# A change to a kernel

A Trainium2 kernel in Tile. Each change is traced through the code before it is run; then its result is given, and at the end why.

## The inputs

From the reference program:

~~~python
kernel_name = 'mk_xattn_seq_d1_seqx_r2_f32fa6'
~~~

The reference program's inputs, by name, type and shape:

~~~text
x: float32 [2, 2048, 640]
ctx_768: float32 [2, 128, 384]
L0_xattn_Wq: float32 [640, 640]
L0_xattn_Wk: float32 [384, 640]
L0_xattn_Wv: float32 [384, 640]
L0_xattn_Wq_ca: float32 [4, 640]
L0_xattn_Wk_ca: float32 [384, 640]
L0_xattn_Wv_ca: float32 [384, 640]
L0_xattn_Wout: float32 [640, 640]
L0_xattn_b_out: float32 [640]
~~~

## The kernel

This version passes the check below. Parts that the changes do not touch are left out, as marked.

~~~python
from contextlib import ExitStack
import concourse.bass as bass
import concourse.tile as tile
from concourse import mybir
from concourse.masks import make_identity
from concourse._compat import with_exitstack
F32 = mybir.dt.float32
F32R = mybir.dt.float32r
AF = mybir.ActivationFunctionType
ALU = mybir.AluOpType
AX = mybir.AxisListType
P = 128
HEADS = 8
T = 4
# ... lines 15 to 19 left out
        self.at = [0.0] * n
# ... lines 21 to 28 left out
class Do:
    def __init__(self, engine, fn, after=None, needs=(), frees=(), marks=(), rank=None, mode=None):
        self.engines = (engine,) if isinstance(engine, str) else engine
        self.fn, self.after, self.needs, self.frees = fn, after, needs, frees
        self.marks, self.rank, self.slots, self.value, self.mode = marks, rank, [], None, mode
# ... lines 34 to 38 left out
        self.gen, self.rank, self.key, self.more, self.last = gen, rank, key, more, Event()
class Desk:
# ... lines 41 to 78 left out
        self.tc, self.nc, self.now, self.spent, self.mode = tc, tc.nc, 0.0, 0.0, None
# ... lines 80 to 90 left out
        task.last.t = self.now
        self.go_on(task, None)
    def go_on(self, task, value):
# ... lines 94 to 101 left out
        op.task, op.at = task, Event()
        op.wait = [task.last] if op.after is None else [self.event(k) for k in op.after]
        op.order = task.rank if op.rank is None else op.rank
        task.last = op.at
# ... lines 106 to 143 left out
        self.now, self.spent, self.landed, self.engine = t, 0.0, None, engine
# ... lines 145 to 150 left out
        op.at.t = end
# ... lines 152 to 156 left out
    def pin(self, ins):
        self.tc.keep_in_program_order(ins)
    def _mode(self, rows, cols):
        mode = tuple(32 if n <= 32 else 64 if n <= 64 else 128 for n in (rows, cols))
        if mode != self.mode or self.idle:
            self.spent += self.START.get(mode, 0.0)
            self.spent += self.DRAIN.get((self.mode, mode), self.DRAINS.get(self.mode, 0.1))
        self.mode, self.idle = mode, False
    def matmul(self, out, lhsT, rhs, **kw):
        self.pin(self.nc.tensor.matmul(out, lhsT, rhs, **kw))
        n = 1
        for size in rhs.shape[1:]:
            n *= size
        self._mode(*lhsT.shape)
        at_once = (P // self.mode[0]) * (P // self.mode[1])
        one = lhsT.dtype == F32R
        self.spent += self.slow() * (1 if one else 2) * max(n / 1.2, 107) / 1e3 / at_once
    def transpose(self, out, in_, ident):
        self.pin(self.nc.tensor.transpose(out, in_, ident))
        self._mode(P, P)
        self.spent += self.slow() * 0.115
    def slow(self):
        return 2 if self.now < self.COLD else 1
    def __getattr__(self, name):
        side, _, what = name.partition("_")
        engine = {"v": self.nc.vector, "a": self.nc.scalar, "g": self.nc.gpsimd}[side]
        base, each = {"v": (0.06, 1.04), "a": (0.13, 0.77), "g": (0.1, 2.1)}[side]
        base += self.MORE.get(name, 0.0)
        def call(*args, **kw):
            self.pin(getattr(engine, what)(*args, **kw))
            most = 0
            for a in (*args, *kw.values()):
                if hasattr(a, "shape") and len(a.shape) > 1:
                    n = 1
                    for size in a.shape[1:]:
                        n *= size
                    most = max(most, n)
            self.spent += base + each * most * (0.5 if what == "memset" else 1) / 1e3
        return call
    def copy(self, dst, src):
        if self.engine == "ACT":
            self.a_copy(dst, src)
        else:
            self.v_tensor_copy(dst, src)
    def dma(self, out, in_, us, issue=0.45, more=2.8):
        self.pin(self.nc.sync.dma_start(out, in_))
        self.spent += issue
        self.channel = max(self.channel, self.now + self.spent) + us
        self.landed = self.channel + more
@with_exitstack
def kernel_body(
# ... lines 208 to 211 left out
    Wq: bass.AP,
# ... lines 213 to 220 left out
):
    nc = tc.nc
    B, S, H = x.shape
    NTOK, CAD = enc.shape[1], enc.shape[2]
    NK = NTOK - T
    D = H // HEADS
    NCH = H // P
# ... lines 228 to 230 left out
    HALF = H // 2
    SCALE = float(D) ** -0.5
    NUM, DEN = CAD - 1, S - 1
    T1 = T - 1
    Y = HEADS * T1
    D2 = 2 * D
    R = D2 - P
    G = 32
    ONE = Y + T
    MAX = 4 * T
    VH = 2 * R
    VR = D - VH
    UNITS = B * NST // 2
    FAST, SPARE, IDLE = 2, 0, 14
    N2 = 3 * G + 2 * B * T
    MB = 4e-6 * P
    desk = Desk(tc)
    matmul, transpose, copy, dma = desk.matmul, desk.transpose, desk.copy, desk.dma
    EITHER = ("ACT", "DVE")
    const = ctx.enter_context(tc.tile_pool(name="const", bufs=1))
    xrow = ctx.enter_context(tc.tile_pool(name="xrow", bufs=1))
    xqp = ctx.enter_context(tc.tile_pool(name="xqp", bufs=1))
    hbm = ctx.enter_context(tc.tile_pool(name="hbm", bufs=1, space=bass.MemoryType.DRAM))
# ... lines 254 to 258 left out
    eas, es, ebs, pTs, sums = Room(2), Room(2), Room(1), Room(0), Room(0)
# ... lines 260 to 266 left out
    def slot(i, name, shape):
        return xqp.tile(shape, F32, tag=f"x{i}", name=name)
    def q_slot(i, name):
        return xqp.tile([P, 4, 512], F32, tag=f"q{i}", name=name)
    ident = const.tile([P, P], F32, name="ident")
    make_identity(nc, ident)
# ... lines 273 to 281 left out
    band(quarter, [[-R, 4]], R)
    ones4 = const.tile([P, 4], F32, name="ones4")
    band(ones4, [[-G, 4]], 1, -ONE)
    ones = const.tile([P, 1], F32, name="ones")
    side2 = const.tile([P, 2], F32, name="side2")
    band(side2, [[-VH, 2]], VH)
    eighth = const.tile([P, HEADS], F32, name="eighth")
    band(eighth, [[-VR, HEADS]], VR)
    fourth = const.tile([P, 4], F32, name="fourth")
    nc.gpsimd.tensor_tensor(fourth, eighth[:, :4], eighth[:, 4:], ALU.add)
    in_group = const.tile([P, 4], F32, name="in_group")
    nc.gpsimd.tensor_tensor(in_group[:, :3], eighth[:, 1:4], eighth[:, 4:7], ALU.add)
    nc.gpsimd.tensor_tensor(in_group[:, 3:], eighth[:, :1], eighth[:, 7:], ALU.add)
    place = {0: (0, 0), 1: (0, 1), 2: (0, 2), 7: (0, 3), 3: (1, 0), 4: (1, 1), 5: (1, 2), 6: (1, 3)}
    s2f = const.tile([P, NCC, HEADS, T], F32, name="s2f")
    nc.gpsimd.memset(s2f, 0.0)
    wq_sb = const.tile([P, NCH, H], F32, tag="wq", name="wq_sb")
    wq4 = const.tile([P, NCH, P], F32, name="wq4")
    wout_sb = const.tile([P, NCH, H], F32, name="wout_sb")
    wyz = const.tile([P, B, 4, G], F32, name="wyz")
    wyz4 = const.tile([P, B, 4, G], F32, name="wyz4")
    nc.gpsimd.memset(wyz, 0.0)
    nc.gpsimd.memset(wyz4, 0.0)
    kmain = const.tile([P, B, 4, NK], F32, name="kmain")
    krest = const.tile([P, 4, B, NK], F32R, name="krest")
    vpad = [const.tile([P, HEADS, VH + 2 * VR], F32, name=f"vpad_{b}") for b in range(B)]
    y_sb = const.tile([P, NSB, 4, 2, 4, G], F32, name="y_sb")
    w2_sb = const.tile([N2 + 1, H], F32, name="w2_sb")
# ... lines 310 to 314 left out
    sp = sp_stack.enter_context(tc.tile_pool(name="setup", bufs=1))
    ctx_sb = sp.tile([NTOK, B, CAD], F32, name="ctx_sb")
    wqca_sb = sp.tile([T, H], F32, name="wqca_sb")
    ctxT = sp.tile([P, NCC, B, NTOK], F32, name="ctxT")
    caT = sp.tile([P, NCC, G], F32, name="caT")
    cadT = sp.tile([P, NCC, G], F32, name="cadT")
    blk = {n: sp.tile([P, 2, 4, G], F32, name=f"blk_{n}") for n in ("k", "v")}
    for t in (caT, cadT, blk["k"], blk["v"]):
        nc.gpsimd.memset(t, 0.0)
    wqcaT = sp.tile([P, NCH, T], F32, name="wqcaT")
    low, bands_of = {}, []
    for name, bands in (
        ("z", (([[-2 * T, 2], [-G, 4]], T, -T, 1.0), ([[-G, 4]], 2, -MAX, 2.0))),
        ("c", (([[-G, 4]], 2 * T, -2 * T, 1.0), ([[-G, 4]], 1, -MAX - 1, 1.0))),
# ... lines 329 to 336 left out
    def load_ca(b):
        desk.g_memset(ca0, 0.0)
        for row in range(0, P, T):
            if row % G < MAX:
                desk.g_dma_start(ca0[row : row + T, :], enc[b, NK:, :])
        desk.landed = desk.now + desk.spent + 3.0
    def halves_of(to, whole, name, **kw):
        yield Do("ACT", lambda: desk.a_copy(to, whole))
        yield Do(
            "DVE",
            lambda: desk.v_scalar_tensor_tensor(to, to, low[name], whole, ALU.mult, ALU.subtract),
            **kw,
        )
    wide_rows = four_rows(xrow.tile([P, 4, H], F32, tag="xr", name="first_rows"))
    row_of = []
    w_c, xt, q_of, rows_of = {}, {}, {}, {}
    def load_w(name, w, **kw):
        def go(at):
            w_c[name] = sp.tile([P, NCC, H], F32, tag=f"w{at[0]}", name=f"w_{name}")
            dma(w_c[name], w.rearrange("(c p) n -> p c n", p=P), 3.5)
            return at[0]
        return Do("SP", go, needs=[(weights, 1)], marks=[("w", name)], **kw)
    def first_loads():
        def whole(at):
            t = xrow.tile([P, 4 * H], F32, tag="xz", name="xz")
            rows_of[0] = t.rearrange("p (k n) -> p k n", k=4)
        yield Do("NONE", whole, [], needs=[(staging, 1)])
        for k in range(4):
            yield Do(
                "SP", lambda k=k: dma(rows_of[0][:, k], x[0, k * P : (k + 1) * P, :], (0.3, 0.9, 1.4, 1.1)[k], more=2.3), [],
                marks=[("xrows", k)],
            )
        for c in range(4):
            yield Do(
                "SP", lambda c=c: dma(wq_sb[:, c, :], Wq[D2 * c + VR : D2 * c + VR + P, :], 0.8), [],
                marks=[("wq", c)],
            )
            if c == 0:
                yield Do("SP", lambda: dma(wqca_sb, Wq_ca, 0.1), [], marks=["wqca"])
                yield Do("SP", lambda: dma(ctx_sb, enc.rearrange("b t c -> t b c"), 1.0), [], marks=["ctx"])
        def last():
            dma(wq_sb[:VR, 4, :], Wq[H - VR :, :], 0.15)
            dma(wq_sb[VR:R, 4, :], Wq[:VR, :], 0.15)
            for g in range(1, 4):
                dma(wq_sb[R * g : R * (g + 1), 4, :], Wq[D2 * g - VR : D2 * g + VR, :], 0.3)
        yield Do("SP", last, [], marks=[("wq", 4)])
        kca = yield load_w("kca", Wk_ca, after=[])
        room_of["kca"] = kca.value
        k = yield load_w("k", Wk, after=[])
        room_of["k"] = k.value
    room_of = {}
    def columns(t, last):
        pairs = t.rearrange("p n (g d) -> p n g d", g=4)
        rest = last.rearrange("p n (j g d) -> p n j g d", g=4, j=2)
        desk.v_tensor_copy(rest[:, :, 0], pairs[:, :, :, :VR])
        desk.v_tensor_copy(rest[:, :, 1], pairs[:, :, :, VR + P :])
    def column(t, last):
        return lambda i, c: t[:, i, D2 * c + VR : D2 * c + VR + P] if c < 4 else last[:, i, :]
    wq_of = column(wq_sb, wq4)
    def between(to, t):
        most = to[:, R:].rearrange("p (g d) -> p g d", g=3)
        desk.v_tensor_copy(most, t[:, D2 - VR : H - VR].rearrange("p (g d) -> p g d", g=3)[:, :, :R])
        desk.v_tensor_copy(to[:, :VR], t[:, H - VR :])
        desk.v_tensor_copy(to[:, VR:R], t[:, :VR])
    def evacuate(dst, src, at=None, **kw):
        return Do(EITHER, lambda: copy(dst, src), frees=[(banks, at)] if at is not None else [], **kw)
    def masks():
        def sums():
            desk.v_tensor_reduce(ones, ones4, AX.X, ALU.add)
            for name, n, m, factor, axis in bands_of:
                if n == 0:
                    desk.v_tensor_reduce(low[name], m, axis, ALU.add)
                else:
                    r = const.tile([P, 1], F32, name=f"sum_{name}")
                    desk.v_tensor_reduce(r, m, AX.X, ALU.add)
                    desk.v_scalar_tensor_tensor(low[name], r, factor, low[name], ALU.mult, ALU.add)
        yield Do("DVE", sums, ["ctx"], rank=0)
    def idle_work():
# ... lines 415 to 417 left out
        to, at = op.value
        for n in range(IDLE):
            def product():
                matmul(to[:, :P], zeros, zeros, start=True, stop=True)
            yield Do("PE", product, [] if n else [op.at], frees=[(banks, at)] if n == IDLE - 1 else [])
    def context():
        for cc in range(NCC):
            def turn(at, cc=cc):
                pt = bank(at[0], f"pt_ctx_{cc}")
                for b in range(B):
                    transpose(
                        pt[:, b * NTOK : (b + 1) * NTOK], ctx_sb[:, b, cc * P : (cc + 1) * P], ident
                    )
                return pt
# ... lines 432 to 438 left out
        def of_ca():
            desk.v_tensor_copy(caT[:, :, : B * T].rearrange("p c (b t) -> p c b t", b=B), ca)
# ... lines 441 to 445 left out
    def x_first():
        op = yield Do("NONE", lambda at: wide_rows[at[0]], [], needs=[(first_rows, 1)])
        at, last = op.slots[0][0], op.value[:, : 4 * P].rearrange("p (k s) -> p k s", k=4)
# ... lines 449 to 451 left out
        xt[0, 0] = op.value, op.slots[0][0]
        flat = op.value.rearrange("p k c s -> p (k c s)")
        for k in range(4):
            yield Fork(one(Do(
                "DVE",
                lambda k=k: between(last[:, k, :], rows_of[0][:, k, :]),
                [("xrows", k)], marks=[("xlast", k)], rank=1,
            )), 1)
        for n0 in range(0, 4 * NCH, 4):
            def turn(s, n0=n0):
                pt = bank(s[0], f"pt_x_{n0}")
                for n in range(n0, n0 + 4):
                    k, c = divmod(n, NCH)
                    src = rows_of[0][:, k, D2 * c + VR : D2 * c + VR + P] if c < 4 else last[:, k, :]
                    transpose(pt[:, n % 4 * P : (n % 4 + 1) * P], src, ident)
                return pt
            op = yield Do("PE", turn, [("xlast", (n0 + 3) // NCH)], needs=[(banks, 1)])
            end = n0 + 4 == 4 * NCH
            yield Fork(
                one(evacuate(
                    flat[:, n0 * P : (n0 + 4) * P], op.value, op.slots[0][0], after=[op.at],
                    marks=[("xpart", n0 // 4)],
                )), 1,
            )
        yield Do(
            "NONE", lambda: None, [("xpart", n) for n in range(NCH)],
            frees=[(first_rows, at), (staging, 0)], marks=[("x", 0, 0)],
        )
    def one(op):
        yield op
    def z_weights():
        rest = sp.tile([T, P], F32, name="wqca_rest")
        yield Do(
            "DVE",
            lambda: between(rest, wqca_sb),
            ["wqca"],
        )
        def turn(at):
            pw = bank(at[0], "pt_wqca")
            for c in range(NCH):
                src = wqca_sb[:, D2 * c + VR : D2 * c + VR + P] if c < 4 else rest
                transpose(pw[:, c * T : (c + 1) * T], src, ident[:T, :T])
            return pw
        op = yield Do("PE", turn, needs=[(banks, 1)])
        yield Do(
            "DVE",
            lambda: desk.v_tensor_copy(wqcaT.rearrange("p c t -> p (c t)"), op.value[:, : NCH * T]),
            frees=[(banks, op.slots[0][0])],
        )
        yield Do(
            "DVE",
            lambda: spread_yz(
                wqcaT.rearrange("p (c x) t -> p c x t", x=1).to_broadcast([P, NCH, B, T]), Y
            ),
            marks=["wz"],
        )
    def spread_yz(w, k0):
        k1 = k0 + w.shape[3]
        for b in range(B):
            desk.v_tensor_copy(wyz[:, b, :, k0:k1], w[:, :4, b, :])
            desk.v_tensor_tensor(
                wyz4[:, b, :, k0:k1], w[:, 4:, b, :].to_broadcast([P, 4, k1 - k0]),
                in_group.unsqueeze(2).to_broadcast([P, 4, k1 - k0]), ALU.mult,
            )
    def by_groups(at, name, rows_, w):
        pg = bank(at, name)
        for cc in range(NCC):
            for g in range(4):
                matmul(
                    pg[G * g : G * (g + 1), :D2], rows_[:, cc, :], w[:, cc, D2 * g : D2 * (g + 1)],
                    start=(cc == 0), stop=(cc == NCC - 1), skip_group_check=True,
                )
        return pg
    def spread_rest(to, rest, t, own):
        for b in range(B):
            n = 2 * t
            desk.v_tensor_tensor(
                to[:, 1, :, n * b : n * (b + 1)].rearrange("p g (j t) -> p g j t", j=2),
                rest[:, t * b : t * (b + 1)].rearrange("p (x y t) -> p x y t", x=1, y=1).to_broadcast(
# ... lines 531 to 534 left out
    def spread_most(to, most, t):
        for j in range(2):
            desk.v_tensor_scalar(
                to[:, 0, :, : B * 2 * t].rearrange("p c (b k) -> p c b k", b=B)[
                    :, :, :, t * j : t * (j + 1)
                ],
                most[:, :, : B * t].rearrange("p c (b t) -> p c b t", b=B),
                side2[:, j : j + 1], None, ALU.mult,
            )
    def by_blocks(name, *products):
        for to, rhs, first in products:
            for c in range(4):
                matmul(
                    to[G * c : G * (c + 1)], blk[name][:, 0, c, :], rhs(c),
                    start=first, stop=False, skip_group_check=True,
                )
        for to, rhs, _ in products:
            matmul(
                to, blk[name][:, 1].rearrange("p g k -> p (g k)"), rhs(4),
                start=False, stop=True, skip_group_check=True,
            )
    def y_weights():
        yield Do("NONE", lambda: None, ["caT", ("w", "kca")])
        op = yield Do(
            "PE", lambda at: by_groups(at[0], "p2_kca", cadT, w_c["kca"]),
# ... lines 560 to 562 left out
        k2 = sp.tile([P, D2], F32, name="k2")
        def out_of():
            copy(k2[:, :P], pg[:, VR : VR + P])
            copy(k2[:, P : P + VR], pg[:, :VR])
            copy(k2[:, P + VR :], pg[:, VR + P : D2])
        yield Do("DVE", out_of, frees=[(banks, op.slots[0][0])])
        wide = sp.tile([P, 2, 4, VR], F32, name="wide")
        fold = sp.tile([P, G], F32, name="fold")
        def apart():
            desk.v_tensor_tensor(
                wide, k2[:, P:].rearrange("p (j x d) -> p j x d", j=2, x=1).to_broadcast([P, 2, 4, VR]),
                quarter.rearrange("p (y g x) -> p y g x", y=1, x=1).to_broadcast([P, 2, 4, VR]),
                ALU.mult,
            )
            desk.v_tensor_reduce(fold, ident.rearrange("p (g k) -> p k g", k=G), AX.X, ALU.add)
        yield Do("DVE", apart)
        def turned(at):
            pt = bank(at[0], "pt_k2")
            transpose(pt[:, :P], k2[:, :P], ident)
            matmul(
                pt[:, P : P + B * T1], wide.rearrange("p j g d -> p (j g d)"), fold[:, : B * T1],
                start=True, stop=True, skip_group_check=True,
            )
            return pt
        op = yield Do("PE", turned, needs=[(banks, 1)])
        def spread(pt=op.value):
            spread_most(blk["k"], pt[:, :P].rearrange("p (c k) -> p c k", c=4), T1)
            spread_rest(
                blk["k"], pt[:, P : P + B * T1], T1,
# ... lines 592 to 607 left out
        pa, at = op.value, op.slots[0]
# ... lines 609 to 616 left out
        for n, (c0, c1) in enumerate(((0, 4), (4, NCH))):
            def turn(s, c0=c0, c1=c1):
                pt = bank(s[0], f"pt_a2_{c0}")
                for c in range(c0, c1):
                    transpose(pt[:, (c - c0) * P : (c - c0 + 1) * P], a2[:, c * P : (c + 1) * P], ident)
                return pt
            op = yield Do("PE", turn, [f"a2 {n}"], needs=[(banks, 1)])
            def spread(pt=op.value, c0=c0, c1=c1):
# ... lines 625 to 639 left out
    def wq_turned():
        yield Do("DVE", lambda: columns(wq_sb, wq4), [("wq", c) for c in range(5)], marks=["wq4"])
        for i in range(NCH):
# ... lines 643 to 649 left out
            for c0, c1 in ((0, 4), (4, NCH)):
                def turn(s, i=i, c0=c0, c1=c1):
                    pt = bank(s[0], f"pt_wq_{i}_{c0}")
# ... lines 653 to 661 left out
    def keys():
# ... lines 663 to 667 left out
        for c in (NCH - 1, *range(NCH - 1)):
# ... lines 669 to 677 left out
            def spread(pk=op.value, c=c):
                pk3 = pk[:, : B * NTOK].rearrange("p (b t) -> p b t", b=B)[:, :, :NK]
                to = kmain[:, :, c, :] if c < 4 else whole.rearrange("p (b k) -> p b k", b=B)
# ... lines 681 to 690 left out
        at = op.slots[0][0]
# ... lines 692 to 710 left out
    def gather_rows():
# ... lines 712 to 727 left out
        def count():
            desk.v_tensor_reduce(counted, steps, AX.X, ALU.add)
            desk.v_tensor_tensor(counted, counted, first, ALU.add)
            desk.v_tensor_copy(query, counted)
        yield Do("DVE", count, marks=["query"])
    def load_wout():
        by_head = Wout.rearrange("(c j d) n -> j d c n", c=4, j=2)
        for j in range(2):
            yield Do(
                "SP", lambda j=j: dma(wout_sb[VH * j : VH * (j + 1), :4, :], by_head[j, :VH], 2.5),
                [("xi", 0, 1)], marks=[("wout", j)],
            )
        def last():
            for h in range(HEADS):
                dma(wout_sb[VR * h : VR * (h + 1), 4, :], Wout[D * h + VH : D * (h + 1), :], 0.15)
            dma(w2_sb[N2:, :], b_out[None, :], 0.1)
        yield Do("SP", last, marks=[("wout", 2)])
    def values_weights():
# ... lines 746 to 748 left out
            "PE", lambda at: by_groups(at[0], "pvca", caT, w_c["vca"]), [("w", "vca"), "caT"],
            needs=[(banks, 1)], frees=[(weights, at_ca)],
        )
        pg = op.value[:, :D2].rearrange("p (j d) -> p j d", j=2)
        vca = sp.tile([P, D2], F32, name="vca")
        def out_of():
            copy(vca[:, :P].rearrange("p (j d) -> p j d", j=2), pg[:, :, :VH])
            copy(vca[:, P:].rearrange("p (j d) -> p j d", j=2), pg[:, :, VH:])
        yield Do(EITHER, out_of, frees=[(banks, op.slots[0][0])])
        def turned(at):
            pt = bank(at[0], "pt_vca")
            transpose(pt[:, :P], vca[:, :P], ident)
            for g in range(4):
                matmul(
                    pt[R * g : R * (g + 1), P : P + B * T], vca[:, P:],
                    ident[:, G * g : G * g + B * T], start=True, stop=True, skip_group_check=True,
                )
            return pt
        op = yield Do("PE", turned, needs=[(banks, 1)])
        def spread(pt=op.value):
            spread_most(blk["v"], pt[:, :P].rearrange("p (c k) -> p c k", c=4), T)
            spread_rest(
                blk["v"], pt[:, P : P + B * T], T,
# ... lines 772 to 774 left out
        for u in range(2):
            cols = slice(u * HALF, (u + 1) * HALF)
            def product(at, u=u, cols=cols):
                pw = bank(at[0], f"pw2_{u}")[:, :HALF]
                by_blocks("v", (pw, lambda c: wout_sb[:, c, cols], True))
                return pw
# ... lines 781 to 786 left out
    def text_values():
# ... lines 788 to 792 left out
        for b in range(B):
            for u in range(2):
# ... lines 795 to 804 left out
                def spread(pv=op.value, b=b, u=u):
                    s4 = pv[:NK, :HALF].rearrange("p (h d) -> p h d", h=4)
                    d4 = vpad[b][:NK, 4 * u : 4 * u + 4, :]
                    copy(d4[:, :, :VH], s4[:, :, :VH])
                    for j in range(2):
                        copy(
                            d4.rearrange("p (g j) d -> p g j d", j=2)[
                                :, :, j, VH + VR * j : VH + VR * (j + 1)
                            ],
                            s4.rearrange("p (g j) d -> p g j d", j=2)[:, :, j, VH:],
# ... lines 815 to 837 left out
    def staged(xi):
        return (
            xi[:, : 4 * 4 * P].rearrange("p (c r a) -> p c r a", c=4, a=R),
            xi[:, 4 * 4 * P :].rearrange("p (r a) -> p r a", a=R),
        )
    def x_load(b, sb, after):
        op = yield Do(
            "SP", lambda at: xrow.tile([P, 4 * H], F32, tag="xz", name=f"xi_{b}_{sb}"), after, needs=[(staging, 1)]
        )
        most, rest = staged(op.value)
        rows_512 = x[b, 512 * sb : 512 * (sb + 1), :]
        v = rows_512.rearrange("(r s) (c d) -> s c r d", s=R, c=4)
        w = rows_512.rearrange("(r s) n -> s r n", s=R)
        for i in range(4):
            part = slice(R * i, R * (i + 1))
            d0 = VR + R * i
            yield Do("SP", lambda: dma(most[part], v[:, :, :, d0 : d0 + R], 2.2, 1.3), [])
            def between_pairs():
                if i:
                    dma(rest[part], w[:, :, D2 * i - VR : D2 * i + VR], 0.6, 0.6)
                else:
                    dma(rest[part, :, :VR], w[:, :, H - VR :], 0.6, 0.6)
                    dma(rest[part, :, VR:], w[:, :, :VR], 0.6, 0.6)
            op = yield Do("SP", between_pairs, [])
        landed = op.at
        desk.event(("xi", b, sb)).t = landed.t
        op = yield Do(
            "NONE", lambda s: slot(s[0], f"xt_{b}_{sb}", [P, 4, NCH, P]), [], needs=[(xslots, 1)]
        )
        t, at = op.value, op.slots[0][0]
        for k in range(5):
            def turn(k=k):
                if k < 4:
                    src = most[:, :, 4 * k : 4 * (k + 1)].rearrange("p c r a -> p c (r a)")
                    desk.v_transpose(t[:, k, :4], src)
                else:
                    src = rest.rearrange("p (k r) a -> p k (r a)", k=4)
                    desk.v_transpose(t[:, :, 4], src)
# ... lines 876 to 880 left out
    def queries(n, after, first=False):
        b, sb = divmod(n, NSB)
        yield Do("NONE", lambda: None, after)
        t, at = xt[b, sb]
        def room(s):
            q_of[n] = q_slot(s[0], f"q_{n}"), s[0]
        if first:
# ... lines 888 to 891 left out
            for i in range(NCH):
                def part(i=i):
# ... lines 894 to 897 left out
                op = yield Do("PE", part, [*after, ("wq", i)])
            for c in range(3):
                yield Fork(one(evacuate(q[:, c, :], pq[c], three[c], after=[op.at], marks=[("qc", n, c)])), 4)
        for c in range(3 if first else 0, NCH):
            def part(s, z=None, c=c):
# ... lines 903 to 909 left out
            op = yield Do("PE", part, [*after, "wq4"], needs=[(banks, 1), *own], mode=(P, P))
            pq, s, q = op.value, op.slots[0][0], q_of[n][0]
            for i0, i1 in ((2, 4), (4, NCH)):
                def part(c=c, i0=i0, i1=i1):
                    for i in range(i0, i1):
                        matmul(pq, wq_of(i, c), t[:, :, i, :], start=False, stop=(i == NCH - 1))
                op = yield Do("PE", part, mode=(P, P))
# ... lines 917 to 922 left out
    def sums_of_wq():
        quarters = wq_sb[:, :4].rearrange("p (k j) (i m d) -> p k i j m d", k=2, i=2, m=2)[:, :, :, :, :, VR : VR + P]
# ... lines 925 to 932 left out
        for i, to, x, y, op in (
            (1, s1, a[1][0], a[1][1], ALU.add), (2, s2, s1, a[0][0], ALU.subtract),
            (4, s4, a[0][1], s2, ALU.subtract), (3, s3, a[0][0], a[1][0], ALU.subtract),
        ):
            if i == 3:
                yield Do("NONE", lambda: None, [("q", n) for n in range(FAST)] + [("ws", 1, 0), ("ws", 1, 1)])
            for j in range(2):
                yield Do(
                    "DVE", lambda: desk.v_tensor_tensor(to[:, j], x[:, j], y[:, j], op), rank=1.5,
# ... lines 942 to 949 left out
        for i, x, y, after in (
            (0, b[0][1], b[0][0], []), (1, b[1][1], w[:, 0], [("xs", n, 0)]),
            (2, b[1][1], b[0][1], []), (3, b[1][0], w[:, 1], [("xs", n, 1)]),
        ):
# ... lines 954 to 959 left out
    def queries_fast(n, after):
# ... lines 961 to 976 left out
        def counted(op, of_sums):
            left["all"] -= 1
            left["sums"] -= of_sums
            if of_sums and not left["sums"]:
                if n + 1 < len(blocks):
                    sums.at[0] = op.at.t
                else:
                    desk.event("last sums").t = op.at.t
            if not left["all"]:
                used(*sb, op)
                if n + 1 == len(blocks):
                    desk.event("last query").t = op.at.t
        def chain(c, steps):
            po, s, at = None, None, []
            for k, ((x, y, plus), ready, (i, u)) in enumerate(steps):
                def product(s=None, z=None, k=k, x=x, y=y):
                    if z:
                        q_of[n] = q_slot(z[0], f"q_{n}"), z[0]
                    to = bank(s[0], f"pq_{n}_{c}") if s else po
# ... lines 996 to 1002 left out
                def fifth(i=i, u=u):
                    for m in range(2):
                        matmul(
                            po[:, m * 2 * P : (m + 1) * 2 * P], wq_of(4, 2 * i + m),
                            t[:, 2 * u : 2 * u + 2, 4, :], start=False, stop=True, skip_group_check=True,
                        )
                if x is not None:
                    needs = ([(banks, 1)] if k == 0 else []) + ([(qslots, 1)] if n not in q_of else [])
                    op = yield Do("PE", product, ready + at, needs=needs, mode=(P, P))
# ... lines 1012 to 1018 left out
                if plus:
                    op = yield Do("PE", fifth, [op.at] + at, mode=(P, P))
# ... lines 1021 to 1023 left out
        def read(i, u, po, s, at, free):
# ... lines 1025 to 1027 left out
            to = q_of[n][0][:, 2 * i : 2 * i + 2, 2 * P * u : 2 * P * (u + 1)]
            src = po.rearrange("p (m t) -> p m t", m=2)
            frees, marks = [(banks, s)] if free else [], [("qr", n, i, u, k)]
            if k == 0:
                yield Fork(one(Do(EITHER, lambda: copy(to, src), [at], frees=frees, marks=marks, rank=0)), 0)
            else:
                yield Fork(one(Do(
                    "DVE", lambda: desk.v_tensor_tensor(to, to, src, ALU.add), [at, ("qr", n, i, u, 0)],
# ... lines 1036 to 1046 left out
    def plain(n, t, c, rank, counted):
        def part(s):
# ... lines 1049 to 1052 left out
        op = yield Do("PE", part, needs=[(banks, 1)], mode=(P, P), rank=rank)
        pq, s = op.value, op.slots[0][0]
        for i0, i1 in ((2, 4), (4, NCH)):
            def part(i0=i0, i1=i1):
                for i in range(i0, i1):
                    matmul(pq, wq_of(i, c), t[:, :, i, :], start=False, stop=(i == NCH - 1))
            op = yield Do("PE", part, mode=(P, P), rank=rank)
# ... lines 1060 to 1066 left out
    def front_rooms():
# ... lines 1068 to 1073 left out
        yield Do("NONE", lambda: None, [("rest", 0, i) for i in range(2)])
        t = xrow.tile([P, 2 * P * NCH * 2], F32, tag="xr", name="x_sums")
        sums.tile = t[:, : 16 * P].rearrange("p (n u s q) -> p n u s q", n=4, u=2, s=2)
# ... lines 1077 to 1088 left out
    def halves_away(n, pq, s, at, first=None):
        away = away_of[n] = hbm.tile([P, 2, 512], F32, tag=f"rest_{n}", name=f"away_{n}")
        for k in range(2):
            cols, needs, frees = slice(2 * P * k, 2 * P * (k + 1)), [], []
# ... lines 1093 to 1101 left out
            yield Fork(one(Do(
                "SP", lambda k=k, z=z, cols=cols: dma(away[:, :, cols], z.bitcast(F32), 0.6), [op.at],
# ... lines 1104 to 1106 left out
    def rest_back(m):
        n, k = divmod(m, 2)
        before = [("rest", m - 1, i) for i in range(2)] if m else []
        op = yield Do("NONE", lambda *i: None, [("away", m)] + before, needs=[(landing, 1)] if m else [])
        t = landing.tile if m else landing.first
        for u in range(2):
            by_rows = away_of[n][VH * u : VH * (u + 1)].rearrange("(g d) i n -> (d i) g n", g=4)
            for e in range(2):
                yield Do(
                    "SP",
                    lambda u=u, e=e, by_rows=by_rows: dma(
                        t[VH * u + G * e : VH * u + G * (e + 1)], by_rows[:, :, 2 * P * k : 2 * P * (k + 1)], 0.7
# ... lines 1119 to 1121 left out
        for i in range(2):
            op = yield Do(
                "NONE", lambda s: s[0], [("landed", m, u, e) for u in range(2) for e in range(2)], needs=[(rests, 1)]
            )
            rest_of[m, i] = rest_tiles[op.value], op.value
            yield Do(
                "ACT", lambda i=i: copy(rest_of[m, i][0], t[:, :, P * i : P * (i + 1)]),
                frees=[(landing, 0)] if i and m else [], marks=[("rest", m, i)], rank=0,
            )
    yz_of, zop_of, o2_of = {}, {}, {}
    def yz_block(b, sb):
        yield Do("NONE", lambda: None, [("x", b, sb)])
        t, at = xt[b, sb]
        def product(s, y):
            yz = yz_of[b, sb] = cap.tile([P, 2, 512], F32, tag="yz", name=f"yz_{b}_{sb}")
            pyz = [bank(i, f"pyz_{b}_{sb}_{u}") for u, i in enumerate(s)]
            for h in (0, 1, 4, 3, 2, 7, 6, 5):
                (u, g), half = place[h], slice(VH * (h % 2), VH * (h % 2 + 1))
                matmul(
# ... lines 1141 to 1152 stand in the diff
        )
        pyz, s, yz = op.value, op.slots[0], yz_of[b, sb]
        used(b, sb, op)
        for u in range(2):
            yield Do(
                "ACT", lambda u=u: desk.a_activation(yz[:, u, :], pyz[u], AF.Identity, bias=ones),
                [op.at], frees=[(banks, s[u])], marks=[("yz", b, sb, u)],
            )
        yield Fork(y_rows(b, sb), 9)
        away = hbm.tile([P, 2, 512], F32, tag=f"z_{sb}", name=f"z_{b}_{sb}") if b else None
        if not b:
            zop = yield from zop_tile(b, sb, [("yz", b, sb, 0)])
        for u in range(2):
            def move(z, u=u):
                zs = cap.tile([P, 512], F32, tag=f"zs{z[0]}", name=f"zs_{b}_{sb}_{u}")
                desk.v_stream_shuffle(
                    zs, yz[:, u, :], [Y + t for t in range(T)] * 4 + [ONE] * 2 + [G - 1] * 14
# ... lines 1170 to 1173 left out
            if b:
                yield Do(
                    "SP", lambda u=u: dma(away[:, u], zs, 1.0), frees=[(zss, i)],
# ... lines 1177 to 1182 left out
        if b:
            both = [("zop", b, sb, u, "away") for u in range(2)]
            zop = yield from zop_tile(b, sb, both)
            for u in range(2):
                def back(z, u=u):
                    zs = cap.tile([P, 512], F32, tag=f"zs{z[0]}", name=f"zb_{b}_{sb}_{u}")
                    dma(zs, away[:, u], 1.0)
                    return zs
                op = yield Do("SP", back, both, needs=[(zss, 1)], rank=0)
# ... lines 1192 to 1203 left out
    def y_rows(b, sb):
        yz = yz_of[b, sb]
        kept = hbm.tile([P, 4, 2, 4 * G], F32, tag=f"y_{b}_{sb}", name=f"y_{b}_{sb}")
        for u in range(2):
# ... lines 1208 to 1215 left out
            def away(t=op.value, u=u):
                dma(kept[:, :, u, :], t.rearrange("p (a n) -> p a n", a=4), 1.0)
            yield Do("SP", away, frees=[(yts, op.slots[0][0])], marks=[("y out", b, sb, u)], rank=0.5)
        both = [("y out", b, sb, u) for u in range(2)]
# ... lines 1220 to 1225 left out
        for a in range(4):
            def back(a=a):
                dma(
                    y_sb[R * a : R * (a + 1), sb].rearrange("p g u s k -> p g (u s k)"),
                    by_tokens[a], 0.4,
                )
            op = yield Do("SP", back, rank=0.5, marks=[("y", b, sb, a)])
    def adapter(b):
        op = yield Do("POOL", lambda: load_ca(b), [("cop", b - 1)] if b else [])
        yield Do(
            "ACT", lambda: desk.a_copy(cop[:, 0, :], ca0), [op.at] + ([("s2 half", b - 1, 0)] if b else [])
# ... lines 1237 to 1246 left out
        last = c_at
        for sb in range(NSB):
            for ct in range(NCC):
                for u in range(2):
                    def scores(s, sb=sb, ct=ct, u=u):
                        q4 = late_sq.tile([P, 4, 512], F32, tag="sq", name=f"s1_{b}_{sb}_{ct}_{u}")
                        for g in range(4):
                            part = slice(G * g, G * (g + 1))
                            matmul(
                                q4[:, g, :], cop[part, 0, ct * P : (ct + 1) * P],
                                zop_of[b, sb][part, u, :], start=True, stop=True,
# ... lines 1258 to 1266 left out
        both, at = op.value, op.slots[0][0]
# ... lines 1268 to 1292 left out
        for j in range(2):
# ... lines 1294 to 1296 left out
            for v in range(PIECES):
                def scores(s, e, j=j, v=v):
                    q4 = late_sq.tile([P, 4, 512], F32, tag="sq", name=f"s2_{b}_{j}_{v}")
                    for st, c, at in pieces(v):
                        for g in range(4):
                            part = slice(G * g, G * (g + 1))
# ... lines 1303 to 1323 left out
        found, at = [], 512 * v
# ... lines 1325 to 1330 left out
    def contract(b, j, acc, at):
        for v in range(PIECES):
            def part(v=v):
# ... lines 1334 to 1351 left out
        def turn(s):
            pt = bank(s[0], f"pt_acc_{b}_{j}")
# ... lines 1354 to 1366 left out
    def second(b):
# ... lines 1368 to 1402 left out
        def turn(s):
            pt = bank(s[0], f"pt_p2_{b}")
# ... lines 1405 to 1408 left out
        pt, s = op.value, op.slots[0][0]
# ... lines 1410 to 1456 left out
    def text_scores(m):
        n = m // 2
        for k, (b, st) in enumerate(tiles(m)):
            def product(s, e, st=st, b=b, k=k):
                q = q_of[n][0]
                part = slice(st % 4 * P, (st % 4 + 1) * P)
                sc = [bank(i, f"sc_{b}_{st}_{u}") for u, i in enumerate(s)]
                for j in range(4):
                    for u in range(2):
                        half = slice(VH * u, VH * (u + 1))
# ... lines 1467 to 1470 left out
                for j in range(4):
                    for u in range(2):
                        half = slice(VH * u, VH * (u + 1))
# ... lines 1474 to 1478 left out
            op = yield Do(
                "PE", product, [("q", n), "keys", ("rest", m, k)], needs=[(banks, 2), (es, 1)], marks=[("sc", m, k)],
                mode=(64, P),
# ... lines 1482 to 1487 left out
    def softmax(m, k, sc, s, i, at):
# ... lines 1489 to 1516 left out
        def share():
# ... lines 1518 to 1521 left out
            to = desk.g_tensor_tensor if desk.engine == "POOL" else desk.v_tensor_tensor
# ... lines 1523 to 1592 left out
        t = const.tile([P, NCH * H], F32, tag="wq", name="wout_sums")
# ... lines 1594 to 1597 left out
        for i, x, y, after in (
            (0, w[0][1], w[0][0], []), (2, w[1][1], w[0][1], []), (1, w[1][1], t[:, 0], [("wsum", 0)]),
            (3, w[1][0], t[:, 1], [("wsum", 1)]),
        ):
# ... lines 1602 to 1628 left out
        desk.landed = desk.now + desk.spent + 6.5
# ... lines 1630 to 1634 left out
    def hidden(m, c0, n, ph):
# ... lines 1636 to 1638 left out
        for k in range(n):
            for h in (2 * (c0 + k), 2 * (c0 + k) + 1) if c0 < 4 else ():
                for i in range(2):
                    part = slice(VH * (h % 2) + R * i, VH * (h % 2) + R * (i + 1))
# ... lines 1643 to 1647 left out
        for h in (0, 2, 4, 6, 1, 3, 5, 7) if c0 == 4 else ():
            part = slice(R * (h // 2), R * (h // 2 + 1))
# ... lines 1650 to 1655 left out
    def text_out_fast(m, rank):
        N = 2 * P
        hs, at_hs = None, None
        for c0, n in ((0, 2), (2, 2), (4, 1)):
# ... lines 1660 to 1663 left out
            op = yield Do(
                "PE", product, [("pT", m), "v done"], needs=[(banks, 1)] + ([(hss, 1)] if c0 == 0 else []),
                frees=[(pTs, room_of["pT", m])] if c0 == 4 else [],
                mode=(P, 32), rank=rank,
            )
            (hs, fifth), at_hs = fast_of[m]
            to = hs[:, c0 : c0 + n].rearrange("p c t -> p (c t)") if c0 < 4 else fifth
# ... lines 1671 to 1676 left out
        last = [fifth[:, i * P : (i + 1) * P] for i in range(2)]
# ... lines 1678 to 1680 left out
        for name, to, x, y, op, after in (
            ("s3", s3, a[0][0], a[1][0], ALU.subtract, of1), ("s1", s1, a[1][0], a[1][1], ALU.add, of2),
            ("s2", s2, s1, a[0][0], ALU.subtract, [("hs", m, "s1")]),
            ("s4", s4, a[0][1], s2, ALU.subtract, [("hs", m, "s2")]),
        ):
# ... lines 1686 to 1702 left out
        def chain(n, steps):
            po, s, at = None, None, []
            for k, ((x, y, plus), after, ((i, u),)) in enumerate(steps):
                def product(s=None, k=k, x=x, y=y, plus=plus):
                    to = bank(s[0], f"po_{m}_{n}") if s else po
# ... lines 1708 to 1710 left out
                    for c, (l, r) in enumerate(pairs):
                        matmul(
                            to[:, :HALF], l, r, start=(k == 0 and c == 0), stop=(c == len(pairs) - 1),
                            skip_group_check=True,
# ... lines 1715 to 1759 left out
    def stored(m, k, both):
# ... lines 1761 to 1764 left out
        if gather_last[m] and not desk.known(("o2", b)):
            part = hbm.tile([P, H], F32, tag=f"early_{m}_{k}", name=f"early_{b}_{st}")
# ... lines 1767 to 1832 left out
    for i, (shape, dtype) in enumerate(_OUTS):
# ... lines 1834 to 1840 left out
~~~

## The check

Each version is built for the chip and then run in the instruction-level simulator with its race detector on. The run must end, and the outputs must be finite and agree with the reference within bounds. A version can fail by a data race, a semaphore race, a deadlock, NaN or inf, wrong values, a read of memory that it has not written, or a refusal by the build. The simulator fills memory that was never written with NaN and refuses most reads of bytes that still belong to an earlier tile. Tile gives a tile its slot at its first write; tiles of one tag take their slots in the order in which the code first writes them, while other ready work may be reordered; a deadlock over slots is found when the kernel is built.

## Change 1, to the kernel above

~~~diff
--- before.py
+++ after.py
@@ -1141,12 +1141,14 @@
                     pyz[u][G * g : G * (g + 1), :], wyz[half, b, h // 2, :], t[half, :, h // 2, :],
                     start=True, stop=False, skip_group_check=True,
                 )
-            for u in range(2):
-                half = slice(2 * R * u, 2 * R * (u + 1))
+            for u, g in ((0, 0), (1, 1), (0, 1), (1, 0), (0, 2), (1, 3), (0, 3), (1, 2)):
+                half = slice(VH * u, VH * (u + 1))
                 matmul(
-                    pyz[u], wyz4[half, b, :, :].rearrange("p g k -> p (g k)"), t[half, :, 4, :],
+                    pyz[u][G * g : G * (g + 1), :], wyz4[half, b, g, :], t[half, :, 4, :],
                     start=False, stop=True, skip_group_check=True,
                 )
+            desk.spent += 0.243
+            desk.mode = (VH, P)
             return pyz
         op = yield Do(
             "PE", product, [("x", b, sb), "wy 0", "wy 1", "wz"], needs=[(banks, 2), (yzs, 1)],
~~~

### Trace

1. The diff has one hunk, inside `product` of `yz_block`.
- The loop `for u in range(2)` becomes eight `(u, g)` pairs.
- `half` changes from `slice(2 * R * u, 2 * R * (u + 1))` to `slice(VH * u, VH * (u + 1))`.
- One matmul into all of `pyz[u]` becomes four, each into `pyz[u][G * g : G * (g + 1), :]` with `wyz4[half, b, g, :]`. The moving operand and flags stay.
- `desk.spent += 0.243` and `desk.mode = (VH, P)` are added.
It touches the PSUM banks `pyz[0]` and `pyz[1]`, `wyz4` and `t`. There are no new tags or semaphores.

2. Sizes. NCH is 5 (`c < 4` plus chunk 4), so H = 640, D = 80, D2 = 160, R = 32, VH = 64, VR = 16, G = 32. `VH = 2 * R` makes the new `half` the same slice: 0:64 for u=0 and 64:128 for u=1.

3. Coverage. The pairs give u=0 the groups 0,1,2,3 and u=1 the groups 1,0,3,2, so each of the eight appears once. The old stationary operand `"p g k -> p (g k)"` put column 32g+k on output partition 32g+k. The new `wyz4[half, b, g, :]` is [64, 32] and lands on partitions 32g to 32g+31.
- First trip (0,0): bank u0, partitions 0:32, rows 0:64.
- Trip (0,2): partitions 64:96.
- Last trip (1,2): bank u1, partitions 64:96, rows 64:128.
Each output element gets the same products as before.

4. Accumulation bits. The first loop runs `start=True` per head into the quadrant given by `place[h]`: heads 0,1,2,7 go to u=0, g=0..3, and heads 3,4,5,6 go to u=1, g=0..3. The Trainium skill, PSUM — Partial Sum Buffer, says a first matmul clears the bits over its bank and only the quadrants it writes, and that groups in different quadrants are independent. Each quadrant is started once over all 512 columns before any new matmul is issued. Each new `start=False` write therefore finds its bits set and adds. `stop=True` now closes each group once.

5. Operands. `wyz4` is zeroed by `nc.gpsimd.memset(wyz4, 0.0)` and filled in part by `spread_yz`. The bytes read are the old bytes, under the same waits `"wy 0", "wy 1", "wz"`. Stationary and moving operands both start at partition 64u. The output starts at 0, 32, 64 or 96 and spans 4×128 = 512 fp32 columns, one bank. All of that is legal.

6. Neighbours on TensorE. The first loop uses `half` from `h % 2` and [64, 32] weights, so its tiling mode is 64×32. Its trips as (bank, g, row tile) are:
h0 (0,0,r0), h1 (0,1,r64), h4 (1,1,r0), h3 (1,0,r64), h2 (0,2,r0), h7 (0,3,r64), h6 (1,3,r0), h5 (1,2,r64).
The old closing matmuls were [64, 128], mode 64×128, which is a different mode. The new ones are 64×32, the same mode as the first loop, with row tile r0 for bank 0 and r64 for bank 1.

7. Do two row tiles of one mode now write one bank and quadrant? Pairing each quadrant's start with its new write:
- (0,0): r0 then r0. (0,2): r0 then r0. (1,0): r64 then r64. (1,2): r64 then r64.
- (0,1): h1 r64, then r0. (0,3): h7 r64, then r0. (1,1): h4 r0, then r64. (1,3): h6 r0, then r64.
Four quadrants receive writes from both row tiles. The same skill page states that different row tiles cannot access one bank at the same time and that software has to synchronise them. It records that two writes from different row tiles of one tiling mode into one bank and quadrant raise the collision error at four or more columns. These have 512.

8. Does anything separate them? `pin` keeps issue order only. Tile gives two TensorE instructions queue order alone, which does not suffice across row tiles. The Trainium skill, TensorE: Matmul & The Clock Gate, says matmuls start and end in program order, yet those on distinct tiles run concurrently a few ns apart, so order does not exclude overlap.
Counting issue positions, h4 is 3rd and new (1,1) is 10th. Between them, array tile (r0, col 32) is not reused, and (r64, col 32) was last used by h1, 2nd. Nothing holds the 10th until the 3rd ends. The 11th, (0,1) on (r0, col 32), follows h4 on that tile, and h4 ends after h1, which may close that pair. The 14th, (1,3) on (r64, col 96), follows only h7, 6th, while h6 is 7th, so that pair stays open. The old mode change between the loops is gone, and no semaphore replaces it.

9. The added `desk` lines feed the cost model only. `desk.mode = (VH, P)` names a mode that no instruction here uses, and it emits nothing. It can shift the schedule, but declared waits remain. The readers `a_activation(yz[:, u, :], pyz[u], ...)` still follow `op.at`.

10. Weighing. Values, coverage, bits and operand rules all close. The fault is the pair h4 and new (1,1), which is issued on every call of `yz_block`: two row tiles in one mode, on bank `pyz[1]`, partitions 32:64, with no wait. The Trainium skill does not say whether the detector reports this pair. The forecast is a PSUM bank conflict.

Verdict before the run: it fails with a data race (chance of passing: 36 in 100).

### Result

The version failed with a data race.

~~~text
PsumBankConflict: PSUM bank conflict (core 0): PE WRITE(pyz_0_0_1_539) and the earlier PE WRITE(pyz_0_0_1_539) both use PSUM bank 1, partitions 32-63, and nothing orders them: the earlier instruction is PE instruction #157 and engine PE is only synchronized with PE instructions through #148. PSUM collision: two Tensor Engine matmuls from different row tiles (stationary operands at SBUF partitions 0 and 64, tiling mode 64x32) write the same PSUM bank quadrant (partitions 32-63 and 32-63) without ordering. The PE array runs different row tiles of one tiling mode concurrently; on trn2 this is NRT error 1004 (PSUM_COLLISION) at 4 or more fp32 columns per matmul and silently wrong sums at 1-2 columns.
Prior Instruction I-542 :  PE Matmult wait:S[DVE_49]>=68 out=[dt.float32@pyz_0_0_1_539_set+16384:[[512, 32], [1, 512]]] in=[dt.float32@xt_0_0_166_set+256:[[2560, 64], [640, 4], [1, 128]], dt.float32@wyz_101_set+64:[[256, 64], [1, 32]]] start_tensor_calc=True stop_tensor_calc=False tile_size=(64, 32) tile_position=(0, 32) 
Current Instruction I-549 :  PE Matmult out=[dt.float32@pyz_0_0_1_539_set+16384:[[512, 32], [1, 512]]] in=[dt.float32@xt_0_0_166_set+164352:[[2560, 64], [640, 4], [1, 128]], dt.float32@wyz4_102_set+16416:[[256, 64], [1, 32]]] start_tensor_calc=False stop_tensor_calc=True tile_size=(64, 32) tile_position=(64, 32) 
~~~

## Trying a fix

Step 10 names this fault: I-542 is head 4's start at row tile 0, I-549 the new (1, 1) at row tile 64, both 64x32, in bank 1, partitions 32-63. Closing matmuls two groups wide get mode 64x64 and restore the mode change for all four mixed quadrants.

~~~diff
--- before.py
+++ after.py
@@ -1142,8 +1142,9 @@
                     start=True, stop=False, skip_group_check=True,
                 )
-            for u, g in ((0, 0), (1, 1), (0, 1), (1, 0), (0, 2), (1, 3), (0, 3), (1, 2)):
+            for u, g in ((0, 0), (1, 2), (0, 2), (1, 0)):
                 half = slice(VH * u, VH * (u + 1))
                 matmul(
-                    pyz[u][G * g : G * (g + 1), :], wyz4[half, b, g, :], t[half, :, 4, :],
+                    pyz[u][G * g : G * (g + 2), :],
+                    wyz4[half, b, g : g + 2, :].rearrange("p g k -> p (g k)"), t[half, :, 4, :],
                     start=False, stop=True, skip_group_check=True,
                 )
~~~

Each bank's closing matmuls stay on one row tile, and they differ in mode from the 64x32 starts, as the passing kernel's 64x128 ones did. Four calls cover partitions 0:64 and 64:128 of both banks once each, with the old products. The risks are that the detector treats 64x64 against 64x32 differently, and that the changed cost estimate moves the schedule and exposes another fault. Both look smaller than the cure. Chance of passing: 85 in 100.

The patched version passed the check.

The run confirms that 64x64 closing matmuls pass behind the 64x32 starts, in the simulator and not on a chip. The patch cures the fault by keeping the two row tiles of a quadrant in different modes. It gives up the 32-column closing tiles and the single mode: eight calls become four. `desk.spent += 0.243` and `desk.mode = (VH, P)` stayed, and no run tested them alone. No other printed place needs the mend.

## Why change 1 failed

The message and the Trainium skill, PSUM — Partial Sum Buffer, give one rule: different row tiles of one tiling mode may not write one bank quadrant unordered. On a chip the collision would be raised if the two overlap; no chip run is shown. The start loop also stands in the passing kernel. There the closing matmul had [64, 128] weights, another mode, which kept it outside this rule.

The trace in hindsight. Steps 7 and 8 decided it, and both hold: the mode became 64×32, and head 4 met the new `(1, 1)` on one quadrant with nothing to order them. Step 8 left out the 9th matmul, new `(0, 0)`, but on its array tile that one follows only head 0, the 1st, so it holds nothing back for the 10th. Step 2 inferred H = 640 from `c < 4` plus chunk 4; the stride 2560 = 4×5×128 in the message agrees. The result settles step 10's doubt: the detector reports this pair, and no guard was inserted. The pairs of heads 6, 1 and 7 were never reported by themselves; the patched version takes all four mixed quadrants out of the shared mode.

To carry over. When a wide matmul is split into smaller tiles, recompute its tiling mode and list, per PSUM bank and quadrant, the start partition of every stationary operand that writes there. Two row tiles of one mode on one quadrant need a wait or an explicit drain, a different mode for one of them, or a layout with one row tile per bank quadrant.
